# A change to a kernel

A Trainium2 kernel in Tile for eight cores. Each change is traced through the code before it is run; then its result is given, and at the end why.

## The inputs

From the reference program:

~~~python
kernel_name = 'mk_perceiver_d1_seqx_r4_b5b664'
~~~

The reference program's inputs, by name, type and shape, before any split over the cores:

~~~text
x: bfloat16 [64, 64, 256]
ctx_768: bfloat16 [64, 256, 192]
L0_xattn_Wq: bfloat16 [256, 512]
L0_xattn_Wk: bfloat16 [192, 512]
L0_xattn_Wv: bfloat16 [192, 512]
L0_xattn_Wo: bfloat16 [512, 256]
L0_xattn_bo: bfloat16 [256]
L0_attn_Wq: bfloat16 [256, 256]
L0_attn_bq: bfloat16 [256]
L0_attn_Wk: bfloat16 [256, 256]
L0_attn_bk: bfloat16 [256]
L0_attn_Wv: bfloat16 [256, 256]
L0_attn_bv: bfloat16 [256]
L0_attn_Wo: bfloat16 [256, 256]
L0_attn_bo: bfloat16 [256]
L0_attn_rw: bfloat16 [16, 16, 64]
L0_ffn_router_w: bfloat16 [256, 8]
L0_ffn_w_in: bfloat16 [8, 256, 256]
L0_ffn_b_in: bfloat16 [8, 256]
L0_ffn_w_out: bfloat16 [8, 256, 256]
L0_ffn_b_out: bfloat16 [8, 256]
~~~

## The kernel

This version passes the check below. Parts that the changes do not touch are left out, as marked.

~~~python
import concourse.bass as bass
import concourse.tile as tile
from concourse import libnrt, mybir
F32 = mybir.dt.float32
BF16 = mybir.dt.bfloat16
ALU = mybir.AluOpType
ACTF = mybir.ActivationFunctionType
AX = mybir.AxisListType
ET = mybir.EngineType
_CORES = ("core_a", "core_b", "hbm")
NT = 4
BIG = -3.0e38
def input_shard_spec():
    return {"x": (_CORES, None, None), "ctx_768": (_CORES, None, None)}
ARRIVAL = {("ctx", 0): 2650, "wk": 4200, ("x", 0): 4100, "wv": 5200, "wq": 6000, ("ctx", 1): 6600, ("x", 1): 7000,
# ... lines 16 to 40 stand in the diff
            self.writers.setdefault(k, []).append(s)
        for d in s.deps:
# ... lines 43 to 91 stand in the diff
    out = outs[0]
    V, S, G, P, D = nc.vector, nc.scalar, nc.gpsimd, nc.tensor, nc.sync
    with (
        tc.sbuf_pool(name="const", bufs=1) as cst,
# ... lines 96 to 101 stand in the diff
            D.dma_start(out=bc[nm][:], in_=ins[nm][:].unsqueeze(0).to_broadcast([128, 256]))
        def load_lw(nm):
            lw[nm] = cst.tile([128, 2, 256], BF16, name="l" + nm)
            D.dma_start(out=lw[nm][:], in_=ins["L0_attn_" + nm][:, :].rearrange("(k p) e -> p k e", p=128))
        bc, lw = {}, {}
        ctx = cst.tile([128, 8, 2, 192], BF16, name="ctx")
        ctxv = ins["ctx_768"][:, :, :].rearrange("b (p u) c -> p b u c", u=2)
        x_sb = cst.tile([128, NT, 256], BF16, name="x_sb")
        xv = ins["x"][:, :, :].rearrange("(t b) i d -> (b i) t d", t=NT)
        wk_sb = cst.tile([128, 2, 512], BF16, name="wk_sb")
        wv_sb = cst.tile([128, 2, 512], BF16, name="wv_sb")
        wq_sb = cst.tile([128, 2, 512], BF16, name="wq_sb")
        D.dma_start(out=ctx[:, 0:2], in_=ctxv[:, 0:2])
        for ab in range(2):
            D.dma_start(out=wk_sb[:, ab, :], in_=ins["L0_xattn_Wk"][64 * ab : 64 * ab + 128, :])
        D.dma_start(out=x_sb[:, 0:2], in_=xv[:, 0:2])
        for ab in range(2):
            D.dma_start(out=wv_sb[:, ab, :], in_=ins["L0_xattn_Wv"][64 * ab : 64 * ab + 128, :])
        D.dma_start(out=wq_sb[:], in_=ins["L0_xattn_Wq"][:, :].rearrange("(k p) e -> p k e", p=128))
        D.dma_start(out=ctx[:, 2:4], in_=ctxv[:, 2:4])
        D.dma_start(out=x_sb[:, 2:4], in_=xv[:, 2:4])
        D.dma_start(out=ctx[:, 4:8], in_=ctxv[:, 4:8])
        bcast("L0_xattn_bo")
        wo_sb = cst.tile([128, 4, 256], BF16, name="wo_sb")
        D.dma_start(out=wo_sb[:], in_=ins["L0_xattn_Wo"][:, :].rearrange("(k p) e -> p k e", p=128))
        bcast("L0_attn_bo")
        rw_sb = cst.tile([128, 2, 64], BF16, name="rw_sb")
        D.dma_start(out=rw_sb[:], in_=ins["L0_attn_rw"][:, :, :].rearrange("(m h) d f -> (h d) m f", m=2))
        lb = cst.tile([128, 2, 2], BF16, name="lb")
        for i, nm in enumerate(("bq", "bk")):
# ... lines 132 to 137 left out
        rt_sb = cst.tile([128, 2, 8], BF16, name="rt_sb")
        D.dma_start(out=rt_sb[:], in_=ins["L0_ffn_router_w"][:, :].rearrange("(k p) e -> p k e", p=128))
        bout = cst.tile([8, 256], BF16, name="bout")
        D.dma_start(out=bout[:], in_=ins["L0_ffn_b_out"][:, :])
        win = cst.tile([128, 8, 2, 256], BF16, name="win")
        wout = cst.tile([128, 8, 2, 256], BF16, name="wout")
        bin_b = cst.tile([128, 8, 2], BF16, name="bin_b")
        for i in range(2):
            D.dma_start(out=win[:, 4 * i : 4 * i + 4], in_=ins["L0_ffn_w_in"][4 * i : 4 * i + 4, :, :].rearrange("e (k p) h -> p e k h", p=128))
            if i == 0:
                D.dma_start(out=bin_b[:], in_=ins["L0_ffn_b_in"][:, :].rearrange("e (m p) -> p e m", p=128), allow_slow_non_contiguous=True)
            D.dma_start(out=wout[:, 4 * i : 4 * i + 4], in_=ins["L0_ffn_w_out"][4 * i : 4 * i + 4, :, :].rearrange("e (k p) h -> p e k h", p=128))
        ident = cst.tile([128, 128], BF16, name="ident")
        v_sb = cst.tile([128, 16, 8, 65], BF16, name="v_sb")
        vext = [cst.tile([128, 16, 17], BF16, name=f"vext{t}") for t in range(NT)]
        kvbd = [cst.tile([128, 2, 8, 34], BF16, name=f"kvbd{t}") for t in range(NT)]
        tops = [cst.tile([128, 2, 8], F32, name=f"top{i}") for i in range(2)]
# ... lines 155 to 161 stand in the diff
        binf = cst.tile([128, 8, 2], F32, name="binf")
        ctxT = cst.tile([128, NT, 2, 512], BF16, name="ctxT")
        kT = cst.tile([128, NT, 4, 512], BF16, name="kT")
        xnT = kp_.tile([128, 2, 512], BF16, name="xnT")
        qT = kp_.tile([128, 4, 512], BF16, name="qT")
        xb = kp_.tile([128, NT, 256], F32, name="xb")
        x1 = kp_.tile([128, NT, 256], F32, name="x1")
        x1b = kp_.tile([128, NT, 256], F32, name="x1b")
        xn2T = kp_.tile([128, 2, 512], BF16, name="xn2T")
        rden = kp_.tile([128, NT, 8], F32, name="rden")
        x2 = kp_.tile([128, NT, 256], F32, name="x2")
        xn3T = kp_.tile([128, 2, 512], BF16, name="xn3T")
        gT = kp_.tile([8, 512], BF16, name="gT")
        osb = [kp_.tile([128, 256], BF16, name=f"osb{t}") for t in range(NT)]
        plan = Plan()
        dma = plan.at
        box = {}
        def tile_of(key, shape, dt=BF16, pool=None, tag=None, bufs=None):
            if key not in box:
                nm = "_".join(str(k) for k in key) if isinstance(key, tuple) else key
                box[key] = (pool or kp_).tile(shape, dt, name=nm, **({"tag": tag, "bufs": bufs} if tag else {}))
            return box[key]
        def claim(b):
            if b.t is None:
                b.t = ps.tile([128, 512 if b.dt is F32 else 1024], b.dt, tag=b.tag, name="bank_" + b.tag, bufs=Plan.BANKS[b.tag])
            return b.t
        def pe(dur, fn, r, w, alloc=(), free=(), chain=0.0, mode="full"):
            plan.add({"PE": (dur, fn)}, r, w, alloc, free, chain, mode)
        def act(cols, fn, r, w, free=(), chain=0.0):
            plan.add({"ACT": (55 + 0.835 * cols, fn)}, r, w, (), free, chain)
        def dve(dur, fn, r, w, free=(), chain=0.0):
            plan.add({"DVE": (dur, fn)}, r, w, (), free, chain)
        def pool(dur, fn, r, w, chain=0.0):
            plan.add({"POOL": (dur, fn)}, r, w, (), (), chain)
        def evac(cols, dst, src, r, w, free=(), chain=0.0, fast=False):
            plan.add({"ACT": (55 + 0.835 * cols, lambda: S.copy(dst(), src())),
# ... lines 198 to 211 stand in the diff
                V.memset(vext[t][:, :, 16:17], 1.0)
            for t in range(NT):
                V.memset(kvbd[t][:], 0.0)
# ... lines 215 to 226 stand in the diff
                    V.tensor_reduce(out=par[:, q : q + 1], in_=idv[:, q], axis=AX.XY, op=ALU.add)
# ... lines 228 to 237 stand in the diff
            def stats(i):
                st = tile_of((nm, "st", i), [128, 6], F32)
                V.bn_stats(out=st[:], in_=src(i))
                V.bn_aggr(out=mv()[:, i, :], in_=st[:])
            def apply(i):
# ... lines 243 to 249 stand in the diff
                 [(nm, "var")], [(nm, "rs")], chain=ch)
            for i in range(n):
                dve(256, lambda i=i: apply(i), [(nm, "rs")], [keys_out[i]], chain=ch)
        def turn(dst, src, key_in, key_out, ch):
            b = Bank(BF16)
            def go():
                for k in range(2):
                    P.transpose(claim(b)[:, k * 128 : k * 128 + 128], src()[:, k * 128 : k * 128 + 128], ident[:])
            pe(132, go, [key_in], [b], [b], chain=ch)
            evac(256, dst, lambda: b.t[:, 0:256].rearrange("p (k c) -> p k c", k=2), [b], [key_out], [b], ch, fast=True)
        def context(t, ch):
            b = Bank(BF16, group="ctx")
            def turns():
                for ab in range(2):
                    for u in range(4):
                        P.transpose(claim(b)[:, ab * 512 + u * 128 : ab * 512 + u * 128 + 128],
                                    ctx[:, 2 * t + u // 2, u % 2, ab * 64 : ab * 64 + 128], ident[:])
# ... lines 267 to 279 left out
            def values(g, be, bo, low):
                je, jo = slice(256 * g, 256 * g + 128), slice(256 * g + 128, 256 * g + 256)
                if low:
                    P.matmul(be.t[:], B()[64:128, je], wv_sb[64:128, 1, :], start=False, stop=True)
                    P.matmul(bo.t[:], A()[0:64, jo], wv_sb[0:64, 0, :], start=False, stop=True)
                else:
                    P.matmul(claim(be)[:], A()[:, je], wv_sb[:, 0, :], start=True, stop=False)
                    P.matmul(claim(bo)[:], B()[:, jo], wv_sb[:, 1, :], start=True, stop=False)
            for fn, wkey in ((keys, "wk"), (values, "wv")):
# ... lines 289 to 291 left out
                for g in range(2):
                    pe(263, lambda g=g, bks=bks, fn=fn: fn(g, *bks[g], True), [(bks[g][0], "hi")], bks[g], chain=ch, mode="rows2")
                    for i in range(2):
                        bk = bks[g][i]
                        if fn is keys:
                            evac(512, lambda g=g, i=i: kT[:, t, 2 * g + i, :], lambda bk=bk: bk.t[:], [bk], [("kT", t)], [bk], ch)
                        else:
                            evac(512, lambda g=g, i=i: v_sb[:, 4 * t + 2 * g + i, :, 0:64],
                                 lambda bk=bk: bk.t[:].rearrange("p (h d) -> p h d", h=8), [bk], [("v", t)], [bk], ch)
        def queries(hf, ch):
            hs = slice(256 * hf, 256 * hf + 256)
# ... lines 303 to 306 left out
            def project(g, b):
                for pr in range(2):
                    for k in range(2):
                        e0 = (2 * g + pr) * 128
                        P.matmul(claim(b)[:, pr * 256 : pr * 256 + 256], wq_sb[:, k, e0 : e0 + 128], xnT[:, k, hs], start=(k == 0), stop=(k == 1))
            for g in range(2):
                b = Bank()
                pe(524, lambda g=g, b=b: project(g, b), [("xnT", hf), "wq"], [b], [b], chain=ch)
                evac(512, lambda g=g: qT[:, 2 * g : 2 * g + 2, hs], lambda b=b: b.t[:].rearrange("p (r c) -> p r c", r=2), [b], [("qT", hf)], [b], ch)
            for i in range(2):
# ... lines 317 to 323 stand in the diff
                for u in range(2):
                    j0 = bb * 256 + u * 128
                    for pr in range(4):
                        for hh in range(2):
                            r = slice(hh * 64, hh * 64 + 64)
# ... lines 329 to 335 stand in the diff
                    act(512, lambda bb=bb, hh=hh, sp=sp: S.activation(P_(bb)[:, hh].rearrange("p u r i -> p (u r i)"), sp[hh].t[:], ACTF.Exp, scale=0.125),
                        [sp[hh]], [("p", t)], [sp[hh]], ch)
            o_sb = lambda: tile_of(("o", t), [128, 8, 64])
            def weighted(g, b):
                ov = claim(b)[:, 0:260].rearrange("p (h e) -> p h e", h=4)
                for h4 in range(4):
                    h = 4 * g + h4
                    for u in range(2):
                        for bb in range(2):
                            P.matmul(ov[bb * 64 : bb * 64 + 64, h4, :], P_(bb)[:, h % 2, u, h // 2, :],
                                     v_sb[:, 4 * t + 2 * bb + u, h, :], start=(u == 0), stop=(u == 1), skip_group_check=True)
            def normalise(g, b):
                ov = b.t[:, 0:260].rearrange("p (h e) -> p h e", h=4)
                rd = rden[:, t, 4 * g : 4 * g + 4]
                V.reciprocal(rd, ov[:, :, 64])
                V.tensor_tensor(out=o_sb()[:, 4 * g : 4 * g + 4, :], in0=ov[:, :, 0:64],
                                in1=rd.unsqueeze(2).to_broadcast([128, 4, 64]), op=ALU.mult)
# ... lines 353 to 359 stand in the diff
                for k in range(4):
                    P.transpose(claim(bt)[:, k * 128 : k * 128 + 128], o_sb()[:, 2 * k : 2 * k + 2, :].rearrange("p h d -> p (h d)"), ident[:])
            def project():
                for k in range(4):
                    P.matmul(claim(by)[:, 0:256], oT()[:, k, :], wo_sb[:, k, :], start=(k == 0), stop=(k == 3))
            pe(264, turns, [("o", t)], [bt], [bt], chain=ch)
            evac(512, lambda: oT()[:].rearrange("p k c -> p (k c)"), lambda: bt.t[:, 0:512], [bt], [("oT", t)], [bt], ch, fast=True)
            pe(524, project, [("oT", t), "wo"], [by], [by], chain=ch)
            dve(335, lambda: V.tensor_tensor(out=x1[:, t, :], in0=xb[:, t, :], in1=by.t[:, 0:256], op=ALU.add), [by, ("xb", t)], [("x1", t)], [by], ch)
# ... lines 369 to 374 stand in the diff
            qp = lambda: tile_of(("qp", t), [128, 2, 2, 2, 128])
            A_ = lambda nm: tile_of((nm, t), [128, 2, 128])
            def project(nm, b):
                for m in range(2):
                    for k in range(2):
                        P.matmul(claim(b)[:, m * 128 : m * 128 + 128], lw[nm][:, k, m * 128 : m * 128 + 128], xn2T[:, k, ts],
                                 start=(k == 0), stop=(k == 1))
            for i, nm in ((1, "Wk"), (0, "Wq")):
# ... lines 383 to 390 stand in the diff
                          "DVE": (598, lambda: V.tensor_scalar(out=dst(), in0=b.t[:], scalar1=0.0, scalar2=None, op0=ALU.max))},
                         [b], [w], (), [b], ch)
            def kfeat(kb):
                for m in range(2):
                    for g in range(2):
                        rs = slice(64 * g, 64 * g + 64)
                        P.matmul(claim(kb[g])[:, m * 256 : m * 256 + 256], A_("Wk")[rs, m, :], rwbd[rs, m, :], start=True, stop=True)
            def qfeat(qb):
                for m in range(2):
                    for pr in range(2):
                        for g in range(2):
                            rs = slice(64 * g, 64 * g + 64)
                            c0 = (m * 2 + pr) * 128
                            P.matmul(claim(qb[g])[:, c0 : c0 + 128], rwbd[rs, m, pr * 128 : pr * 128 + 128], A_("Wq")[rs, m, :], start=True, stop=True)
            def values(b):
                for k in range(2):
                    P.matmul(claim(b)[:, 0:256], xn2T[:, k, ts], lw["Wv"][:, k, :], start=(k == 0), stop=(k == 1))
            kb, qb, bv = [Bank(), Bank()], [Bank(), Bank()], Bank()
# ... lines 409 to 418 left out
            at = lambda pr: (pr // 4, (pr % 4) // 2, pr % 2)
            def kvsum(bk):
                for bb in range(2):
                    r = slice(bb * 64, bb * 64 + 64)
                    P.matmul(claim(bk[bb])[:, 0:272], epsb[r, :], vext[t][r, :, :].rearrange("p h d -> p (h d)"),
                             start=True, stop=False, skip_group_check=True)
                for pr in range(8):
                    m, g, p2 = at(pr)
                    for bb in range(2):
                        r = slice(bb * 64, bb * 64 + 64)
                        P.matmul(claim(bk[bb])[:, pr * 34 : pr * 34 + 34], kp()[r, g, m, p2 * 128 : p2 * 128 + 128],
                                 vext[t][r, 2 * pr : 2 * pr + 2, :].rearrange("p h d -> p (h d)"),
                                 start=False, stop=(pr == 7), skip_group_check=True)
            def reads(bn):
                for bb in range(2):
                    P.matmul(claim(bn)[bb * 64 : bb * 64 + 64, 0:272], epsb[:, 0:64], kvbd[t][:, bb].rearrange("p r e -> p (r e)"),
                             start=True, stop=False, skip_group_check=True)
                for pr in range(8):
                    m, g, p2 = at(pr)
                    for bb in range(2):
                        P.matmul(claim(bn)[bb * 64 : bb * 64 + 64, pr * 34 : pr * 34 + 34], qp()[:, g, m, p2, bb * 64 : bb * 64 + 64],
                                 kvbd[t][:, bb, pr, :], start=False, stop=(pr == 7), skip_group_check=True)
            def normalise(bn):
                nv = bn.t[:, 0:272].rearrange("p (h e) -> p h e", h=16)
                rn = tile_of(("rn", t), [128, 16], F32)
                V.tensor_scalar(out=rn[:], in0=nv[:, :, 16], scalar1=1e-6, scalar2=None, op0=ALU.add)
                V.reciprocal(rn[:], rn[:])
                V.tensor_tensor(out=tile_of(("o2", t), [128, 16, 16])[:], in0=nv[:, :, 0:16],
                                in1=rn[:].unsqueeze(2).to_broadcast([128, 16, 16]), op=ALU.mult)
            def project2(by):
# ... lines 449 to 455 stand in the diff
                    evac(136, lambda bb=bb, rs=rs, cs=cs: kvbd[t][rs, bb, :, cs],
# ... lines 457 to 463 stand in the diff
            layernorm(lambda i: x2[:, t, :], 1, [("x2", t)], [("xn3", t)], ch, f"ln3_{t}")
            turn(lambda: xn3T[:, :, ts], lambda: box[f"ln3_{t}", 0], ("xn3", t), ("xn3T", t), ch)
        def router(hf, ch):
            T = lambda nm, shape, dt=F32: tile_of((nm, hf), [128, 2] + shape, dt)
            b, bt = Bank(), Bank(BF16)
            def logits(tt):
                tsl = slice((2 * hf + tt) * 128, (2 * hf + tt) * 128 + 128)
                for k in range(2):
                    P.matmul(claim(b)[:, tt * 8 : tt * 8 + 8], xn3T[:, k, tsl], rt_sb[:, k, :], start=(k == 0), stop=(k == 1))
            lgx, top = lgxs[hf], tops[hf]
            def best():
                mx = T("mx", [8])
                for tt in range(2):
                    V.max(out=mx[:, tt, :], in_=lgx[:, tt, 0:8])
                V.tensor_tensor(out=T("z", [8])[:], in0=lgx[:, :, 0:8], in1=mx[:, :, 0:1].to_broadcast([128, 2, 8]), op=ALU.subtract)
            def mark():
                V.tensor_copy(top[:, :, 0:2], T("mx", [8])[:, :, 0:2])
                for tt in range(2):
                    V.match_replace(out=T("rep", [14])[:, tt, :], in_to_replace=top[:, tt, :], in_values=lgx[:, tt, :], imm_value=BIG)
            def gates():
                th, z, pr, sm, rep = T("th", [8]), T("z", [8]), T("pr", [8]), T("sm", []), T("rep", [14])
                V.tensor_scalar(out=z[:], in0=th[:], scalar1=-1.0, scalar2=1.0, op0=ALU.mult, op1=ALU.add)
# ... lines 486 to 511 stand in the diff
                             start=(tt == 0), stop=False, skip_group_check=True)
            def hidden(e, b):
# ... lines 514 to 536 stand in the diff
                    pe(262, lambda e=e, tt=tt: project(e, tt), [("hg", n), ("y0", hf), ("wout", e // 4)], [("y", n), ("ye", hf, tt)], chain=ch)
            for tt in range(2):
                t = 2 * hf + tt
                dve(335, lambda t=t, tt=tt: V.tensor_tensor(out=osb[t][:], in0=x2[:, t, :], in1=by.t[:, tt * 256 : tt * 256 + 256], op=ALU.add),
                    [("ye", hf, tt), ("x2", t)], [("osb", t)], [by] if tt else (), ch)
        for key, at in ARRIVAL.items():
            dma[key] = at
        late_constants()
        for hf in range(2):
            queries(hf, CH["q"][hf])
        for t in range(NT):
# ... lines 548 to 564 stand in the diff
            for arm in tc.SwitchCoreId([ET.Pool, ET.SP], n=128):
                rank = arm.logical % 8
                root = libnrt.PhysicalAddress.from_phys(
                    libnrt.logical_to_physical_core_id(arm.logical - rank, 0))
                if rank:
                    mask = libnrt.get_dma_mask_from_physical(arm.pa.phys, root.phys)
                    for t in range(NT):
                        cc.remote_dma(gath[:, t, rank - 1, :], osb[t][:], remote_sem=cc.sems[t],
                                      pid=root.pnc, routing_id=root.rid, dma_engine_mask=mask)
                else:
                    cc.wait_entry_barrier(synchronizes=[gath[:]])
                    for t in range(NT):
# ... lines 577 to 583 left out
~~~

## The check

Each version is built for the chip and then run in the instruction-level simulator with its race detector on. The run must end, and the outputs must be finite and agree with the reference within bounds. A version can fail by a data race, a semaphore race, a deadlock, NaN or inf, wrong values, a read of memory that it has not written, or a refusal by the build. The simulator fills memory that was never written with NaN and refuses most reads of bytes that still belong to an earlier tile. Tile gives a tile its slot at its first write; tiles of one tag take their slots in the order in which the code first writes them, while other ready work may be reordered; a deadlock over slots is found when the kernel is built.

## Change 1, to the kernel above

~~~diff
--- before.py
+++ after.py
@@ -16,25 +16,26 @@
            ("ctx", 2): 8200, ("ctx", 3): 8200, "bo": 8400, "wo": 9200, "bo2": 9400, "rw": 9600, "lb": 9800, "lWk": 10200,
            "lWq": 10600, "lWv": 11000, "bv": 11200, "lWo": 11600, "rt": 11800, "bout": 12000, ("win", 0): 13600, "bin": 14400,
            ("wout", 0): 16000, ("win", 1): 17600, ("wout", 1): 19200}
-CH = {"q": (0, 0), "c": (0, 0, 0, 0), "a": (0, 0, 0, 0), "l": (0, 0, 0, 0), "r": (0, 0), "e": (0, 0)}
+CH = {"q": (0, 0), "c": (0, 0, 0, 0), "a": (0, 0, 0, 0), "l": (0, 0, 0, 0), "r": (0, 0), "e": (0, 0), "g": 20000}
 class Bank:
     def __init__(self, dt=F32, tag="m", group=None):
         self.dt, self.tag, self.group, self.t = dt, tag, group, None
 class Step:
-    def __init__(self, opts, r, w, alloc, free, chain, mode):
-        self.opts, self.r, self.w, self.alloc, self.free, self.chain, self.mode = opts, r, w, alloc, free, chain, mode
-        self.deps, self.users, self.end, self.rank = set(), [], None, 0.0
+    def __init__(self, opts, r, w, alloc, free, chain, mode, lag):
+        self.opts, self.r, self.w, self.alloc, self.free = opts, r, w, alloc, free
+        self.chain, self.mode, self.lag = chain, mode, lag
+        self.deps, self.users, self.end, self.eng, self.rank = set(), [], None, None, 0.0
 class Plan:
-    BIAS = 0.0
     BANKS = {"m": 7, "y": 1}
     QUOTA = {"ctx": 4, "moe": 4}
-    LAT = 130.0
+    LAT = {"PE": 197.0, "DVE": 155.0, "ACT": 160.0, "POOL": 75.0, "SP": 2000.0}
     SWITCH = 109.0
-    SHARED = 350.0
+    SHARED = 0.0
+    PRIO = None
     def __init__(self):
         self.steps, self.writers, self.at = [], {}, {}
-    def add(self, opts, r=(), w=(), alloc=(), free=(), chain=0.0, mode=None):
-        s = Step(opts, r, w, alloc, free, chain, mode)
+    def add(self, opts, r=(), w=(), alloc=(), free=(), chain=0.0, mode=None, lag=None):
+        s = Step(opts, r, w, alloc, free, chain, mode, lag)
         for k in r:
             s.deps.update(self.writers.get(k, ()))
         for k in w:
@@ -43,49 +44,66 @@
             d.users.append(s)
         self.steps.append(s)
         return s
+    def ranks(self):
+        for s in reversed(self.steps):
+            dur, eng = min((o[0], e) for e, o in s.opts.items())
+            lag = s.lag or self.LAT[eng]
+            s.rank = dur + max((u.rank + lag for u in s.users), default=0.0)
     def order(self):
-        for s in reversed(self.steps):
-            dur = min(o[0] for o in s.opts.values())
-            s.rank = dur + max((u.rank + self.LAT for u in s.users), default=0.0)
+        self.ranks()
+        steps = self.steps
+        prio = self.PRIO or [s.chain - s.rank for s in steps]
+        index = {s: i for i, s in enumerate(steps)}
+        missing = [len(s.deps) for s in steps]
+        at = [max([self.at.get(k, 0.0) for k in s.r if not isinstance(k, Bank)], default=0.0) for s in steps]
+        ready = {i: {e: at[i] for e in s.opts} for i, s in enumerate(steps) if not s.deps}
         free_at, mode = {}, "full"
-        banks = {k: [0.0] * n for k, n in self.BANKS.items()}
-        quota = {k: [0.0] * n for k, n in self.QUOTA.items()}
-        left, done, out = list(self.steps), set(), []
-        while left:
+        pools = {k: [0.0] * n for k, n in {**self.BANKS, **self.QUOTA}.items()}
+        out = []
+        while ready:
             best = None
-            for s in left:
-                if not s.deps <= done:
-                    continue
-                ready = max([d.end + self.LAT for d in s.deps] + [self.at.get(k, 0.0) for k in s.r] + [0.0])
-                for have, want in ((banks, [b.tag for b in s.alloc]), (quota, [b.group for b in s.alloc if b.group])):
-                    for tag in set(want):
-                        av, n = sorted(have[tag]), want.count(tag)
-                        ready = max(ready, av[n - 1]) if ready is not None and len(av) >= n else None
-                if ready is None:
-                    continue
-                for eng, (dur, fn) in s.opts.items():
-                    start = max(ready + (self.SHARED if eng == "DVE" and len(s.opts) > 1 else 0.0), free_at.get(eng, 0.0))
+            for i, when in ready.items():
+                s, hold = steps[i], 0.0
+                if s.alloc:
+                    want = [b.tag for b in s.alloc] + [b.group for b in s.alloc if b.group]
+                    for k in set(want):
+                        n, av = want.count(k), sorted(pools[k])
+                        hold = max(hold, av[n - 1]) if len(av) >= n else 1e12
+                    if hold >= 1e12:
+                        continue
+                for eng, t in when.items():
+                    start = max(t, hold, free_at.get(eng, 0.0))
+                    if eng == "DVE" and len(when) > 1:
+                        start = max(start, t + self.SHARED)
                     if eng == "PE" and s.mode != mode:
                         start += self.SWITCH
-                    key = (start + self.BIAS * (s.chain > 0), s.chain - s.rank)
+                    key = (start, prio[i])
                     if best is None or key < best[0]:
-                        best = (key, s, eng, dur, fn, start)
-            key, s, eng, dur, fn, start = best
-            s.end = start + dur
+                        best = (key, i, eng)
+            (start, _), i, eng = best
+            s = steps[i]
+            dur, fn = s.opts[eng]
+            s.eng, s.end = eng, start + dur
             free_at[eng] = s.end
+            lag = s.lag or self.LAT[eng]
             if eng == "PE":
                 mode = s.mode
             for b in s.alloc:
-                banks[b.tag].remove(min(banks[b.tag]))
-                if b.group:
-                    quota[b.group].remove(min(quota[b.group]))
+                for k in (b.tag, b.group):
+                    if k:
+                        pools[k].remove(min(pools[k]))
             for b in s.free:
-                banks[b.tag].append(s.end + self.LAT)
-                if b.group:
-                    quota[b.group].append(s.end + self.LAT)
-            left.remove(s)
-            done.add(s)
+                for k in (b.tag, b.group):
+                    if k:
+                        pools[k].append(s.end + lag)
+            del ready[i]
+            for u in set(s.users):
+                j = index[u]
+                missing[j] -= 1
+                if not missing[j]:
+                    ready[j] = {e: max([at[j]] + [d.end + (60.0 if d.eng == e else d.lag or self.LAT[d.eng]) for d in u.deps]) for e in u.opts}
             out.append((start, eng, dur, fn, s))
+        assert len(out) == len(steps)
         return out
 def kernel(tc, ins, outs):
     nc = tc.nc
@@ -96,6 +114,7 @@
         tc.sbuf_pool(name="work", bufs=2) as wk,
         tc.sbuf_pool(name="keep", bufs=1) as kp_,
         tc.psum_pool(name="ps", bufs=2) as ps,
+        tc.tile_pool(name="dr", bufs=1, space=bass.MemoryType.DRAM) as dr,
     ):
         def bcast(nm):
             bc[nm] = cst.tile([128, 256], BF16, name="bc_" + nm)
@@ -155,7 +174,9 @@
         lgxs = [cst.tile([128, 2, 14], F32, name=f"lgx{i}") for i in range(2)]
         mhalf = cst.tile([128, NT], F32, name="mhalf")
         epsb = cst.tile([128, 128], BF16, name="epsb")
-        sel = cst.tile([8, 8, 128], BF16, name="sel")
+        flag = cst.tile([1, 1], mybir.dt.int32, name="flag")
+        gB = [cst.tile([128, 8, 256], BF16, name=f"gB{i}") for i in range(2)]
+        gd = [dr.tile([8, 256], BF16, name=f"gd{i}") for i in range(2)]
         par = cst.tile([128, 4], F32, name="par")
         rwbd = cst.tile([128, 2, 256], BF16, name="rwbd")
         lbf = cst.tile([128, 2, 2], F32, name="lbf")
@@ -198,14 +219,14 @@
                       "DVE": ((cols / (2 if fast else 1) + 62) / 0.96, lambda: V.tensor_copy(dst(), src()))}, r, w, (), free, chain)
         SM = 80.0
         def constants():
-            warm = tile_of("warm", [128, 512])
-            V.memset(warm[:], 0.0)
+            warm = gB[0][:, 0:2, :].rearrange("p e c -> p (e c)")
+            V.memset(warm, 0.0)
             V.memset(ident[:], 0.0)
             G.affine_select(out=ident[:], in_=ident[:], compare_op=ALU.not_equal, fill=1.0, base=0,
                             pattern=[[-1, 128]], channel_multiplier=1)
             b = Bank()
             for _ in range(4):
-                P.matmul(claim(b)[:], warm[:, 0:128], warm[:], start=True, stop=True)
+                P.matmul(claim(b)[:], warm[:, 0:128], warm, start=True, stop=True)
             V.memset(mhalf[:], -0.5)
             V.memset(v_sb[:, :, :, 64:65], 1.0)
             for t in range(NT):
@@ -215,12 +236,8 @@
             for hf in range(2):
                 V.memset(tops[hf][:, :, 2:8], BIG)
                 V.memset(lgxs[hf][:, :, 8:14], BIG)
-            V.memset(sel[:], 0.0)
             V.memset(epsb[:], 1e-6)
         def late_constants():
-            def seldiag():
-                G.affine_select(out=sel[:], in_=sel[:], compare_op=ALU.not_equal, fill=1.0, base=0,
-                                pattern=[[-1, 8], [0, 128]], channel_multiplier=1)
             def block_rw():
                 idv = ident[:].rearrange("p (a four d) -> p four a d", four=4, d=16)
                 for q in range(4):
@@ -228,10 +245,9 @@
                 for q in range(4):
                     V.tensor_scalar(out=rwbd[:, :, q * 64 : q * 64 + 64], in0=rw_sb[:], scalar1=par[:, q : q + 1],
                                     scalar2=None, op0=ALU.mult)
-            pool(1033, seldiag, (), ["sel"])
             pool(130, lambda: G.tensor_copy(lbf[:], lb[:]), ["lb"], ["lbf"])
             pool(140, lambda: G.tensor_copy(binf[:], bin_b[:]), ["bin"], ["binf"])
-            dve(1100, block_rw, ["rw"], ["rwbd"])
+            dve(1060, block_rw, ["rw"], ["rwbd"])
         def layernorm(src, n, keys_in, keys_out, ch, nm):
             mv = lambda: tile_of((nm, "mv"), [128, n, 2], F32)
             rs = lambda: tile_of((nm, "rs"), [128, n], F32)
@@ -243,7 +259,7 @@
                 V.tensor_scalar(out=tile_of((nm, i), [128, 256])[:], in0=src(i), scalar1=mv()[:, i, 0:1],
                                 scalar2=rs()[:, i : i + 1], op0=ALU.subtract, op1=ALU.mult)
             for i in range(n):
-                dve(480, lambda i=i: stats(i), [keys_in[i]], [(nm, "mv")], chain=ch)
+                dve(537, lambda i=i: stats(i), [keys_in[i]], [(nm, "mv")], chain=ch)
             dve(SM, lambda: V.tensor_scalar(out=rs()[:], in0=mv()[:, :, 1], scalar1=1e-5, scalar2=None, op0=ALU.add),
                 [(nm, "mv")], [(nm, "var")], chain=ch)
             pool(340 + 165 * n, lambda: G.tensor_tensor(out=rs()[:], in0=rs()[:], in1=mhalf[:, 0:n], op=ALU.pow),
@@ -317,7 +333,7 @@
                 t = 2 * hf + i
                 pool(623, lambda t=t: G.tensor_tensor(out=xb[:, t, :], in0=x_sb[:, t, :], in1=bc["L0_xattn_bo"][:], op=ALU.add),
                      [("x", hf), "bo"], [("xb", t)], ch)
-        def xattn(t, ch):
+        def xattn(t, ch, safe=False):
             P_ = lambda bb: tile_of(("p", t, bb), [128, 2, 2, 4, 64])
             def scores(bb, sp):
                 tok = slice(t * 128 + bb * 64, t * 128 + bb * 64 + 64)
@@ -329,7 +345,25 @@
                             c0 = (u * 4 + pr) * 64
                             P.matmul(claim(sp[hh])[:, c0 : c0 + 64], kT[r, t, pr, j0 : j0 + 128], qT[r, pr, tok],
                                      start=True, stop=True, skip_group_check=True)
-            for bb in range(2):
+            def shifted(h):
+                pr, hh = h // 2, h % 2
+                r = slice(hh * 64, hh * 64 + 64)
+                b, bt = Bank(), Bank(BF16)
+                mx = tile_of(("mx_s", h % 2), [128, 2], F32)
+                pn = tile_of(("pn_s", h % 2), [128, 256])
+                for bb in range(2):
+                    P.matmul(claim(b)[bb * 64 : bb * 64 + 64, 0:256], qT[r, pr, t * 128 + bb * 64 : t * 128 + bb * 64 + 64],
+                             kT[r, t, pr, bb * 256 : bb * 256 + 256], start=True, stop=True)
+                V.tensor_reduce(out=mx[:, 0:1], in_=b.t[:, 0:256], axis=AX.X, op=ALU.max)
+                V.tensor_scalar(out=mx[:, 1:2], in0=mx[:, 0:1], scalar1=-0.125, scalar2=None, op0=ALU.mult)
+                S.activation(pn[:], b.t[:, 0:256], ACTF.Exp, bias=mx[:, 1:2], scale=0.125)
+                for u in range(2):
+                    P.transpose(claim(bt)[:, u * 128 : u * 128 + 128], pn[:, u * 128 : u * 128 + 128], ident[:])
+                for bb in range(2):
+                    V.tensor_copy(P_(bb)[:, hh, :, pr, :], bt.t[:, 0:256].rearrange("p (u b i) -> p b u i", u=2, b=2)[:, bb])
+            for h in range(8 if safe else 0):
+                plan.add({"DVE": (0, lambda h=h: shifted(h))}, (), (), (), (), ch)
+            for bb in range(0 if safe else 2):
                 sp = [Bank(), Bank()]
                 pe(264, lambda bb=bb, sp=sp: scores(bb, sp), [("kT", t), ("qT", t // 2)], sp, sp, chain=ch, mode="rows2")
                 for hh in range(2):
@@ -353,7 +387,7 @@
             for g in range(2):
                 b = Bank()
                 pe(264, lambda g=g, b=b: weighted(g, b), [("p", t), ("v", t)], [b], [b], chain=ch, mode="cols2")
-                dve(480, lambda g=g, b=b: normalise(g, b), [b], [("o", t)], [b], ch)
+                dve(552, lambda g=g, b=b: normalise(g, b), [b], [("o", t), ("rden", t)], [b], ch)
             bt, by = Bank(BF16), Bank()
             oT = lambda: tile_of(("oT", t), [128, 4, 128])
             def turns():
@@ -369,6 +403,21 @@
             pool(623, lambda: G.tensor_tensor(out=x1b[:, t, :], in0=x1[:, t, :], in1=bc["L0_attn_bo"][:], op=ALU.add), [("x1", t), "bo2"], [("x1b", t)], ch + 2000)
             layernorm(lambda i: x1[:, t, :], 1, [("x1", t)], [("xn2", t)], ch, f"ln2_{t}")
             turn(lambda: xn2T[:, :, t * 128 : t * 128 + 128], lambda: box[f"ln2_{t}", 0], ("xn2", t), ("xn2T", t), ch)
+        def check():
+            b = Bank()
+            ok = tile_of("ok", [128, NT, 8], F32)
+            n = tile_of("n_ok", [128, 2], F32)
+            nb = tile_of("n_okb", [128, 2])
+            def count():
+                V.tensor_scalar(out=ok[:], in0=rden[:], scalar1=1e18, scalar2=None, op0=ALU.is_le)
+                V.scalar_tensor_tensor(out=ok[:], in0=rden[:], scalar=1e-18, in1=ok[:], op0=ALU.is_ge, op1=ALU.mult)
+                V.tensor_reduce(out=n[:, 0:1], in_=ok[:], axis=AX.XY, op=ALU.add)
+                V.tensor_copy(nb[:, 0:1], n[:, 0:1])
+                V.memset(nb[:, 1:2], 1.0)
+            dve(450, count, [("rden", t) for t in range(NT)], ["nok"], chain=CH["g"])
+            pe(60, lambda: P.matmul(claim(b)[0:1, 0:1], nb[:, 0:1], nb[:, 1:2], start=True, stop=True), ["nok"], [b], [b], chain=CH["g"])
+            dve(SM, lambda: V.tensor_scalar(out=flag[:], in0=b.t[0:1, 0:1], scalar1=128.0 * NT * 8 - 0.5, scalar2=None, op0=ALU.is_lt),
+                [b], ["flag"], [b], CH["g"])
         def linear(t, ch):
             ts = slice(t * 128, t * 128 + 128)
             kp = lambda: tile_of(("kp", t), [128, 2, 2, 256])
@@ -383,8 +432,8 @@
                 b = Bank()
                 pe(270, lambda nm=nm, b=b: project(nm, b), [("xn2T", t), "l" + nm], [b], [b], chain=ch)
                 for m in range(2):
-                    plan.add({"ACT": (165, lambda nm=nm, b=b, m=m, i=i: S.activation(A_(nm)[:, m, :], b.t[:, m * 128 : m * 128 + 128], ACTF.Identity, bias=lbf[:, i, m : m + 1])),
-                              "DVE": (200, lambda nm=nm, b=b, m=m, i=i: V.tensor_scalar(out=A_(nm)[:, m, :], in0=b.t[:, m * 128 : m * 128 + 128], scalar1=lbf[:, i, m : m + 1], scalar2=None, op0=ALU.add))},
+                    plan.add({"ACT": (251, lambda nm=nm, b=b, m=m, i=i: S.activation(A_(nm)[:, m, :], b.t[:, m * 128 : m * 128 + 128], ACTF.Identity, bias=lbf[:, i, m : m + 1])),
+                              "DVE": (258, lambda nm=nm, b=b, m=m, i=i: V.tensor_scalar(out=A_(nm)[:, m, :], in0=b.t[:, m * 128 : m * 128 + 128], scalar1=lbf[:, i, m : m + 1], scalar2=None, op0=ALU.add))},
                              [b, "lbf"], [(nm, t)], (), [b] if m else (), ch)
             def relu(dst, b, w):
                 plan.add({"ACT": (482, lambda: S.activation(dst(), b.t[:], ACTF.Relu)),
@@ -449,7 +498,7 @@
                 for k in range(2):
                     P.matmul(claim(by)[:, 0:256], box["o2T", t][:, k, :], lw["Wo"][:, k, :], start=(k == 0), stop=(k == 1))
             bk, bn, by = [Bank(), Bank()], Bank(), Bank()
-            pe(420, lambda: kvsum(bk), [("kp", t), ("vext", t)], bk, bk, chain=ch, mode="rows2")
+            pe(450, lambda: kvsum(bk), [("kp", t), ("vext", t)], bk, bk, chain=ch, mode="rows2")
             for bb in range(2):
                 for hh in range(2):
                     rs, cs = slice(64 * hh, 64 * hh + 64), slice(17 * hh, 17 * hh + 17)
@@ -457,7 +506,7 @@
                          lambda bb=bb, rs=rs, cs=cs: bk[bb].t[:, 0:272].rearrange("p (r e) -> p r e", r=8)[rs, :, cs],
                          [bk[bb]], [("kvbd", t)], [bk[bb]] if hh else (), ch)
             pe(420, lambda: reads(bn), [("qp", t), ("kvbd", t)], [bn], [bn], chain=ch, mode="cols2")
-            dve(640, lambda: normalise(bn), [bn], [("o2", t)], [bn], ch)
+            dve(839, lambda: normalise(bn), [bn], [("o2", t)], [bn], ch)
             turn(lambda: tile_of(("o2T", t), [128, 2, 128])[:], lambda: box["o2", t][:].rearrange("p h d -> p (h d)"), ("o2", t), ("o2T", t), ch)
             pe(262, lambda: project2(by), [("o2T", t), "lWo"], [by], [by], chain=ch)
             dve(335, lambda: V.tensor_tensor(out=x2[:, t, :], in0=x1b[:, t, :], in1=by.t[:, 0:256], op=ALU.add), [by, ("x1b", t)], [("x2", t)], [by], ch)
@@ -486,26 +535,30 @@
                 V.reciprocal(z[:], z[:])
                 V.scalar_tensor_tensor(out=pr[:], in0=th[:], scalar=1.0, in1=z[:], op0=ALU.add, op1=ALU.mult)
                 V.tensor_reduce(out=sm[:], in_=pr[:], axis=AX.X, op=ALU.add)
+                V.scalar_tensor_tensor(out=th[:], in0=rep[:, :, 0:8], scalar=BIG, in1=pr[:], op0=ALU.is_equal, op1=ALU.mult)
                 V.reciprocal(sm[:], sm[:])
-                V.scalar_tensor_tensor(out=pr[:], in0=rep[:, :, 0:8], scalar=BIG, in1=pr[:], op0=ALU.is_equal, op1=ALU.mult)
-                V.tensor_tensor(out=T("gb", [8], BF16)[:], in0=pr[:], in1=sm[:].unsqueeze(2).to_broadcast([128, 2, 8]), op=ALU.mult)
+                V.tensor_tensor(out=T("gb", [8], BF16)[:], in0=th[:], in1=sm[:].unsqueeze(2).to_broadcast([128, 2, 8]), op=ALU.mult)
             def turns():
                 for tt in range(2):
                     P.transpose(claim(bt)[0:8, tt * 128 : tt * 128 + 128], T("gb", [8], BF16)[:, tt, :], ident[:])
             for tt in range(2):
                 pe(70, lambda tt=tt: logits(tt), [("xn3T", 2 * hf + tt), "rt"], [b], [b] if tt == 0 else (), chain=ch)
             evac(16, lambda: lgx[:, :, 0:8], lambda: b.t[:, 0:16].rearrange("p (t e) -> p t e", t=2), [b], [("lg", hf)], [b], ch)
-            dve(300, best, [("lg", hf)], [("z", hf)], (), ch)
+            dve(366, best, [("lg", hf)], [("z", hf)], (), ch)
             act(16, lambda: S.activation(T("th", [8])[:], T("z", [8])[:], ACTF.Tanh, scale=0.5), [("z", hf)], [("th", hf)], chain=ch)
-            dve(300, mark, [("z", hf)], [("rep", hf)], (), ch)
-            dve(800, gates, [("th", hf), ("rep", hf)], [("gb", hf)], chain=ch)
+            dve(364, mark, [("z", hf)], [("rep", hf)], (), ch)
+            dve(1200, gates, [("th", hf), ("rep", hf)], [("gb", hf)], chain=ch)
             pe(132, turns, [("gb", hf)], [bt], [bt], chain=ch)
             dve(200, lambda: V.tensor_copy(gT[:, hf * 256 : hf * 256 + 256], bt.t[0:8, 0:256]), [bt], [("gT", hf)], [bt], ch)
-        def experts(hf, ch):
+            hs = slice(hf * 256, hf * 256 + 256)
+            plan.add({"SP": (500, lambda: D.dma_start(out=gd[hf][:], in_=gT[:, hs]))}, [("gT", hf)], [("gd", hf)], chain=ch, lag=2000.0)
+            plan.add({"SP": (500, lambda: D.dma_start(out=gB[hf][:], in_=gd[hf][:].unsqueeze(0).to_broadcast([128, 8, 256])))},
+                     [("gd", hf)], [("gB", hf)], chain=ch, lag=3000.0)
+        def experts(hf, ch, redo=""):
             hs = slice(hf * 256, hf * 256 + 256)
             by = Bank(tag="y")
-            H = lambda e: tile_of(("h", hf, e), [128, 2, 256], pool=wk, tag="h", bufs=4)
-            HG = lambda e: tile_of(("hg", hf, e), [128, 2, 256], pool=wk, tag="hg", bufs=4)
+            H = lambda e: tile_of(("h" + redo, hf, e), [128, 2, 256], pool=wk, tag="h", bufs=8)
+            HG = lambda e: tile_of(("hg" + redo, hf, e), [128, 2, 256], pool=wk, tag="hg", bufs=4)
             def bias():
                 for tt in range(2):
                     P.matmul(claim(by)[:, tt * 256 : tt * 256 + 256], gT[:, hf * 256 + tt * 128 : hf * 256 + tt * 128 + 128], bout[:],
@@ -514,23 +567,20 @@
                 for m in range(2):
                     for k in range(2):
                         P.matmul(claim(b)[:, m * 256 : m * 256 + 256], win[:, e, k, m * 128 : m * 128 + 128], xn3T[:, k, hs], start=(k == 0), stop=(k == 1))
-            def spread(e, b):
-                P.matmul(claim(b)[:, 0:256], sel[:, e, :], gT[:, hs], start=True, stop=True)
-            def gate(e, b):
-                V.tensor_tensor(out=HG(e)[:], in0=H(e)[:], in1=b.t[:, 0:256].unsqueeze(1).to_broadcast([128, 2, 256]), op=ALU.mult)
+            def gate(e):
+                V.tensor_tensor(out=HG(e)[:], in0=H(e)[:], in1=gB[hf][:, e, :].unsqueeze(1).to_broadcast([128, 2, 256]), op=ALU.mult)
             def project(e, tt):
                 for k in range(2):
                     P.matmul(claim(by)[:, tt * 256 : tt * 256 + 256], HG(e)[:, k, tt * 128 : tt * 128 + 128], wout[:, e, k, :],
                              start=False, stop=(e == 7 and k == 1), skip_group_check=True)
             for e in range(8):
-                b, bg = Bank(group="moe"), Bank(group="moe")
+                b = Bank(group="moe")
                 n = 8 * hf + e
                 pe(524, lambda e=e, b=b: hidden(e, b), [("xn3T", 2 * hf), ("xn3T", 2 * hf + 1), ("win", e // 4)], [b], [b], chain=ch)
                 for m in range(2):
-                    act(256, lambda e=e, b=b, m=m: S.activation(H(e)[:, m, :], b.t[:, m * 256 : m * 256 + 256], ACTF.Gelu_apprx_tanh, bias=binf[:, e, m : m + 1]),
-                        [b, "binf", ("hg", n - 4), "exps"], [("h", n)], [b] if m else (), ch)
-                pe(131, lambda e=e, bg=bg: spread(e, bg), [("gT", hf), "sel"], [bg], [bg], chain=ch)
-                dve(598, lambda e=e, bg=bg: gate(e, bg), [bg, ("h", n), ("y", n - 4)], [("hg", n)], [bg], ch)
+                    act(363, lambda e=e, b=b, m=m: S.activation(H(e)[:, m, :], b.t[:, m * 256 : m * 256 + 256], ACTF.Gelu_apprx_tanh, bias=binf[:, e, m : m + 1]),
+                        [b, "binf", ("hg", n - 8), "exps"], [("h", n)], [b] if m else (), ch)
+                dve(331, lambda e=e: gate(e), [("gB", hf), ("h", n), ("y", n - 4)], [("hg", n)], (), ch)
                 if e == 0:
                     pe(262, bias, [("gT", hf), "bout"], [("y0", hf)], [by], chain=ch)
                 for tt in range(2):
@@ -548,17 +598,37 @@
             context(t, CH["c"][t])
         for t in range(NT):
             xattn(t, CH["a"][t])
+        check()
         for t in range(NT):
             linear(t, CH["l"][t])
         for hf in range(2):
             router(hf, CH["r"][hf])
         plan.writers["exps"] = [w for t in range(NT) for w in plan.writers["p", t]]
-        for hf in range(2):
-            experts(hf, CH["e"][hf])
+        experts(0, CH["e"][0])
+        cut = len(plan.steps)
+        experts(1, CH["e"][1])
+        first = set(plan.steps[:cut])
         with tc.manual_schedule(engines={ET.PE, ET.Activation, ET.DVE, ET.Pool}):
             constants()
-            for start, eng, dur, fn, s in plan.order():
-                fn()
+            order = plan.order()
+            for start, eng, dur, fn, s in order:
+                if s in first:
+                    fn()
+            unsafe = nc.values_load(flag[0:1, 0:1], min_val=0, max_val=1)
+            with tc.If(unsafe > 0):
+                main, plan = plan, Plan()
+                for t in range(NT):
+                    xattn(t, 0.0, safe=True)
+                    linear(t, 0.0)
+                for hf in range(2):
+                    router(hf, 0.0)
+                experts(0, 0.0, "_redo")
+                for s in plan.steps:
+                    fn = s.opts["ACT"][1] if "ACT" in s.opts else next(iter(s.opts.values()))[1]
+                    fn()
+            for start, eng, dur, fn, s in order:
+                if s not in first:
+                    fn()
         gath = kp_.tile([128, NT, 7, 256], BF16, name="gath")
         outv = out[:, :, :].rearrange("b i d -> (b i) d").rearrange("(r t p) d -> t p r d", r=8, t=NT)
         with tc.collective(replica_groups=[list(range(8))], shared_outs=[gath[:]], sems=NT) as cc:
~~~

### Trace

1. Diff in order.
 - `CH` gains `"g"`. `Step` gains `lag` and `eng`. `Plan` gets per-engine `LAT`, `SHARED` 0 and a rewritten `order()`.
 - A DRAM pool `dr` is added. `sel` is replaced by `flag`, `gB` (2 x [128,8,256] BF16) and `gd`. `warm` becomes a view of `gB[0]`.
 - `seldiag` goes. Several durations change.
 - `xattn` gains `safe`/`shifted`, with `mx_s` and `pn_s`. `normalise` also writes the key `("rden", t)`. `check()` fills `flag`.
 - `gates` writes its masked product to `th`. The router adds two SP DMAs. `experts` reads `gB`, `h` has 8 slots, and `spread` goes.
 - The emission is split around `values_load` and `tc.If`.

2. `order()`. Can it stop early or lose a step?
 - `missing` is `len(s.deps)`, and `users` receives one entry per member of the set `deps`, so each count reaches 0 exactly once.
 - "exps" is put into `writers` before `experts` runs.
 - Banks return to `pools` when the freeing step is emitted, so a claim always follows a release already in the list and at most 7 `m` banks are live.
 - The steps that free banks mostly claim none. The longest holder is router bank `b`, waiting for a second `xn3T`: at most two banks.
 - `hidden` holds up to 4 "moe" banks until "exps"; that needs `xn3T` of two tiles, long after most scores. A stuck planner would need 6 held banks while scores are pending, which the ranks do not favour.

3. Could `hidden(1,e)` starve `hidden(0,e)` of the quota?
 - The activation of n=8 needs `("hg", 0)`, n=12 needs `("hg", 4)`.
 - The tail below `hidden(0,7)` goes gate 7, activation 15, gate 15, project; below `hidden(1,0)` it goes gate 8, project, gate 12, project. The differing pieces are 358+160=518 against 262+197=459, so `hidden(0,7)` ranks first.
 - If `hidden(1,0..3)` ran early, they would wait on hg 0..3, whose banks were already taken. No cycle follows.

4. Split emission. `experts(0)` has no dependency on `experts(1)`, so filtering by `first` preserves order within each part. Removing steps only lowers the number of live banks. Tag `y` has one bank: `by` of half 0 has its last reader, the `osb` add, before the If, and half 1 claims it afterwards.

5. Slots of `h` and `hg`.
 - e=0..7 of half 0 take 8 fresh `h` slots. `hg` 4 waits on `("y", 0)`, written by both `tt` projects; `hg` 7 waits on y 3.
 - Redo tiles have new keys, `"h_redo"`, and reuse slots whose gates are all emitted. Half 1 comes after both. Every wait points to earlier work.

6. `gB` path.
 - `gT[:, hs]` is [8,256], written by a DVE copy. SP stores it to `gd[hf]`, then loads it broadcast as [128,8,256].
 - Two DMAs through one queue are not ordered for read after write, as the Trainium skill states under DMA, so a completion wait is required. Both accesses go through the tile `gd[hf]`, so Tile tracks the RAW and emits that wait. SP is outside `manual_schedule` but still tracked.
 - `warm` writes `gB[0][:, 0:2, :]`, and the four matmuls read it before the load is issued in code; the WAR is tracked on that tile.
 - `gate` reads `gB[hf][:, e, :]`, all 128 partitions, written by the load. Both SBUF inputs start at partition 0, so they share a quadrant. The values are the same BF16 numbers that `spread` copied exactly into fp32.

7. `gates`. `th` is last read when `pr` is built; it is then overwritten with (rep == BIG) * pr. `sm` has summed `pr` already. The product `th * 1/sm` equals the old one.

8. `check`.
 - `rden` is fully written by 4 tiles x 2 groups before `count`, through `("rden", t)`.
 - `ok` is [128,4,8], reduced over XY to [128,1] in F32, at most 32, exact in BF16. `nb` columns 0 and 1 are both written.
 - The matmul gives [1,1] = 128*32 = 4096, and 4096 < 4095.5 is false, so `flag` is 0. Ordinary softmax sums have reciprocals inside 1e-18..1e18. The int32 output lies in SBUF, so the PSUM width rule is not touched.

9. The If body is built though not taken.
 - `main, plan = plan, Plan()` rebinds the closure variable, so `pe`, `act` and `dve` append to the new plan. Program order is a valid order; the `box` tiles whose keys the first pass also uses exist already.
 - In `shifted`, matmul operands share partitions `r`, outputs sit at partitions 0 and 64, transposes go BF16 to BF16, and the copy shapes [128,2,64] match. `bias=mx[:, 1:2]` is [128,1].
 - `values_load` comes after the step that writes `flag`, and Tile tracks that tile. The Trainium skill does not say how a register load behaves inside a manual schedule.

10. SBUF bytes per partition.
 - Constants and kept tiles: inputs ctx 6144, x 2048, wk/wv/wq 6144, bc 1536 (assuming one hidden `bv`), lw 4096, wo 2048, rw 256, win+wout 16384; subtotal 38656.
 - ident 256, v_sb 16640, vext 2176, kvbd 4352, epsb 256, gB 8192, rwbd 1024, bout 512: 72064.
 - kT 16384, ctxT 8192, xnT 2048, qT 4096, four F32 residuals 16384, xn2T+xn3T 4096, gT 1024, osb 2048: 126336.
 - p 16384, o+oT 8192, qp+kp 16384, Wk/Wq tiles 4096, layernorm outputs 6144, o2+o2T 4096: 181632.
 - h 8192, hg 4096, gath 14336, pn_s 1024: 209280.
 - Small tiles padded to 32 bytes come to about 3200, giving about 212500 against about 212,800. It fits by roughly 300 bytes, and some tile lines are left out, so this is tight. Folding `warm` into `gB[0]` saves 1024.

11. Weighing. No race, unwritten read or wrong value was found. The riskiest new access is the load of `gB` from `gd`, closed by Tile's dependency on `gd[hf]`. The remaining risks are the space total of step 10 and the If inside the manual schedule; neither is shown to fail on the printed lines. The forecast is a pass, with a build refusal as the main alternative.

Verdict before the run: it passes the check (chance of passing: 64 in 100).

### Result

The version passed the check.

## Why change 1 passed

A near version deadlocked:

~~~text
concourse.bass_interp.DeadlockException: Deadlock detected!
Tile hg_0_6_1518 (needed by I-1519, InstTensorTensor from kernel.py::571) is waiting for a slot of tag 'hg' of pool 'work' (bufs=4); all of that tag's slots are held by hg_0_0_1504, hg_0_1_1512, hg_0_2_1502, hg_0_3_1508.
If the tiles on a line above must be live at the same time, raise bufs= for their tag or give some of them another tag.
Core 0, ins I-1523, InstTensorTensor from kernel.py::571 deadlocked waiting for instruction I-1519, InstTensorTensor from kernel.py::571 to start in instruction I-1523
[cut]
~~~

From that version to this one:

~~~diff
--- before.py
+++ after.py
@@ -555,9 +555,9 @@
             plan.add({"SP": (500, lambda: D.dma_start(out=gB[hf][:], in_=gd[hf][:].unsqueeze(0).to_broadcast([128, 8, 256])))},
                      [("gd", hf)], [("gB", hf)], chain=ch, lag=3000.0)
-        def experts(hf, ch):
+        def experts(hf, ch, redo=""):
             hs = slice(hf * 256, hf * 256 + 256)
             by = Bank(tag="y")
-            H = lambda e: tile_of(("h", hf, e), [128, 2, 256], pool=wk, tag="h", bufs=8)
-            HG = lambda e: tile_of(("hg", hf, e), [128, 2, 256], pool=wk, tag="hg", bufs=4)
+            H = lambda e: tile_of(("h" + redo, hf, e), [128, 2, 256], pool=wk, tag="h", bufs=8)
+            HG = lambda e: tile_of(("hg" + redo, hf, e), [128, 2, 256], pool=wk, tag="hg", bufs=4)
             def bias():
                 for tt in range(2):
@@ -623,5 +623,5 @@
                 for hf in range(2):
                     router(hf, 0.0)
-                experts(0, 0.0)
+                experts(0, 0.0, "_redo")
                 for s in plan.steps:
                     fn = s.opts["ACT"][1] if "ACT" in s.opts else next(iter(s.opts.values()))[1]
~~~

The easiest place to break was the redo of `experts(0, 0.0, "_redo")` inside `tc.If(unsafe > 0)`. `tile_of` returns the object already in `box` for a repeated key, and `hg` has `bufs=4`. A slot is released only after all accessors of its tile.

The near version called `experts(0, 0.0)` with the same keys `("hg", hf, e)`. All eight `hg` tiles of the first pass were therefore used again in the If body, which the code emits after all eight gates of the first pass. The first four to be written filled the slots and could not be released before it, while the next one, expert 6's, needed a slot before the If. The message names this: `hg_0_6_1518` waits while `hg_0_0_1504`, `hg_0_1_1512`, `hg_0_2_1502` and `hg_0_3_1508` hold all four. That the later use in the If keeps them held is read from the differing lines; the message names only the held tiles.

Here `("hg" + redo, hf, e)` makes new tiles. Each first-pass `hg` tile ends with its own projects, so the plan's `("y", n - 4)` order frees a slot. The deciding rule comes from code and message together: a slot stays held until its tile's last access. `h` has `bufs=8`, exactly half 0's eight tiles, so the message stops at `hg`. The If body's values are not run, if `flag` is 0 as likely.

On a chip. No chip run of this version is shown, and a pass in the simulator leaves that open.

The trace in hindsight. The forecast was right. Step 5 decided it: "Redo tiles have new keys, "h_redo", and reuse slots whose gates are all emitted." It did not say that the old keys would have kept the first four `hg` tiles alive into the If, and step 11 ranked other risks first. Step 3 gives a wrong tail for `hidden(0,7)`: since gate n also waits on `("y", n - 4)`, the longest path runs gate 7, project 7, gate 11, project 11, gate 15, project 15, so 518 against 459 is not the deciding comparison. Its conclusion stands, because this path is longer still than the one below `hidden(1,0)`. The result settles the doubts of steps 9 and 10: the register load and If inside the manual schedule build, and SBUF space suffices; the recount again gives 209280 bytes before small tiles. Steps 2 and 10 leaned on estimates or left-out lines, such as the `bv` broadcast.

To carry over. When a code path is emitted a second time through cached tile handles, check whether it reuses tiles of a tag with fewer slots than tiles, since the second use extends the first pass's lifetimes past the point where its own later tiles need slots.
